# Attention megakernel: normalisation split between ScalarE and GpSimd, and the row maximum sent by its own DMA ahead of the score row

A Trainium2 kernel in raw Bass, reviewed for correctness before it was run.

## The reference

~~~python
import numpy as np
import jax
import jax.numpy as jnp
def _softmax(x, axis=-1):
    return jax.nn.softmax(x, axis=axis)
def _gelu(x):
    return jax.nn.gelu(x, approximate=True)
def _silu(x):
    return jax.nn.silu(x)
def _sigmoid(x):
    return jax.nn.sigmoid(x)
def _layernorm(x, axis=-1, eps=1e-05):
    m = jnp.mean(x, axis=axis, keepdims=True)
    v = jnp.var(x, axis=axis, keepdims=True)
    return (x - m) / jnp.sqrt(v + eps)
def _scatter_add(tgt, idx, src, axis=0):
    return tgt.at[idx].add(src)
def _segment_sum(src, seg, n):
    return jax.ops.segment_sum(src, seg, n)
kernel_name = 'mk_adj_preln_d2_adj_r2_321b0d'
def setup_inputs(seed: int=0):
    np.random.seed(seed)
    _w = jnp.asarray
    def _rec_inputs():
        import jax
        import jax.numpy as jnp
        _gk = jax.random.key(seed)
        x = -0.0002928 + 1 * jax.random.normal(jax.random.fold_in(_gk, 1), (8, 1024, 128), jnp.float32)
        _a = jax.random.bernoulli(jax.random.fold_in(_gk, 2), 0.015625, (8, 1024, 1024))
        adj = _a.astype(jnp.int32)
        return (x, adj)
    x, adj = _rec_inputs()
    def _L0_gnn_setup():
        import jax, jax.numpy as jnp
        import numpy as np
        IN_F = 128
        OUT_F = 128
        ALPHA = 0.2
        def _xavier(key, shape, gain=1.414):
            fan_in, fan_out = (shape[0], shape[1])
            limit = gain * np.sqrt(6.0 / (fan_in + fan_out))
            return jax.random.uniform(key, shape, jnp.float32, -limit, limit)
        key = jax.random.key(seed)
        k1, k2, k3, k4 = jax.random.split(key, 4)
        B, N = (8, 1024)
        h = jax.random.normal(k1, (B, N, IN_F), jnp.float32)
        adj = jax.random.randint(k2, (B, N, N), 0, 2, jnp.int32)
        W = _xavier(k3, (IN_F, OUT_F))
        a = _xavier(k4, (2 * OUT_F, 1))
        return {'h': h, 'adj': adj, 'W': W, 'a': a}
    _L0_gnn_all = _L0_gnn_setup()
    _L0_gnn_in = {k: v for k, v in _L0_gnn_all.items() if k in ('W', 'a')}
    del _L0_gnn_all
    def _L1_gnn_setup():
        import jax, jax.numpy as jnp
        import numpy as np
        NEG_INF = -1000000000.0
        LEAKY_SLOPE = 0.2
        key = jax.random.key(seed)
        k1, k2, k3, k4 = jax.random.split(key, 4)
        B, N, D_in, D_out = (8, 1024, 128, 128)
        x = jax.random.normal(k1, (B, N, D_in), dtype=jnp.float32)
        adj_matrix = jax.random.randint(k2, (B, N, N), 0, 2, dtype=jnp.int32)
        W = jax.random.normal(k3, (D_out, D_in), dtype=jnp.float32) / np.sqrt(D_in)
        a = jax.random.normal(k4, (1, 2 * D_out), dtype=jnp.float32) / np.sqrt(2 * D_out)
        return {'x': x, 'adj_matrix': adj_matrix, 'W': W, 'a': a}
    _L1_gnn_all = _L1_gnn_setup()
    _L1_gnn_in = {k: v for k, v in _L1_gnn_all.items() if k in ('W', 'a')}
    del _L1_gnn_all
    return {'x': x, 'adj': adj, 'L0_gnn_W': _L0_gnn_in['W'], 'L0_gnn_a': _L0_gnn_in['a'], 'L1_gnn_W': _L1_gnn_in['W'], 'L1_gnn_a': _L1_gnn_in['a']}
def reference(x, adj, L0_gnn_W, L0_gnn_a, L1_gnn_W, L1_gnn_a):
    import jax
    import jax.numpy as jnp
    def _L0_gnn_ref(h, adj, W, a):
        import jax, jax.numpy as jnp
        import numpy as np
        IN_F = 128
        OUT_F = 128
        ALPHA = 0.2
        def _xavier(key, shape, gain=1.414):
            fan_in, fan_out = (shape[0], shape[1])
            limit = gain * np.sqrt(6.0 / (fan_in + fan_out))
            return jax.random.uniform(key, shape, jnp.float32, -limit, limit)
        Wh = jnp.einsum('bni,io->bno', h, W)
        a1 = a[:OUT_F, 0]
        a2 = a[OUT_F:, 0]
        e1 = Wh @ a1
        e2 = Wh @ a2
        e = e1[:, :, None] + e2[:, None, :]
        e = jnp.where(e > 0, e, ALPHA * e)
        neg = jnp.float32(-9000000000000000.0)
        scores = jnp.where(adj > 0, e, neg)
        attention = jax.nn.softmax(scores, axis=2)
        h_prime = jnp.einsum('bnm,bmo->bno', attention, Wh)
        return jax.nn.elu(h_prime)
    def _L1_gnn_ref(x, adj_matrix, W, a):
        import jax, jax.numpy as jnp
        import numpy as np
        NEG_INF = -1000000000.0
        LEAKY_SLOPE = 0.2
        h = jnp.einsum('bnd,od->bno', x, W)
        D = h.shape[-1]
        a_left, a_right = (a[0, :D], a[0, D:])
        e = (h @ a_left)[:, :, None] + (h @ a_right)[:, None, :]
        e = jnp.where(e > 0, e, LEAKY_SLOPE * e)
        e = jnp.where(adj_matrix == 0, NEG_INF, e)
        alpha = jax.nn.softmax(e, axis=-1)
        return jnp.einsum('bij,bjd->bid', alpha, h)
    h = jnp.maximum(_layernorm(x, axis=-1), 0.0)
    x = x + _L0_gnn_ref(h, adj, L0_gnn_W, L0_gnn_a)
    h = jnp.maximum(_layernorm(x, axis=-1), 0.0)
    x = x + _L1_gnn_ref(h, adj, L1_gnn_W, L1_gnn_a)
    return x
_drawn_inputs = setup_inputs
def setup_inputs(seed=0):
    import zlib
    import numpy as np
    out = dict(_drawn_inputs(seed))
    spreads = {}
    factors = {}
    for name, (base, spread) in spreads.items():
        noise = np.random.default_rng([zlib.crc32(name.encode()), seed]).standard_normal(out[name].shape)
        drawn = base * np.exp(spread * noise) if base else spread * noise
        out[name] = jnp.asarray(drawn.astype(out[name].dtype))
    for name, factor in factors.items():
        out[name] = (out[name] * factor).astype(out[name].dtype)
    return out
~~~

## The kernel before

This version passed the check below.

Parts that the change does not touch are left out, as marked.

~~~python
from contextlib import ExitStack
import concourse.bass as bass
from concourse import mybir
P = 128
F32 = mybir.dt.float32
I32 = mybir.dt.int32
ALU = mybir.AluOpType
ACT = mybir.ActivationFunctionType
AX_X = mybir.AxisListType.X
SLOPE = 0.2
EPS = 1e-5
EMPTY = 2.0 ** -112
Q_SCALE = 2.0 ** 80
def gat_two_layers(nc, x, adj, w0, w0t, a0, w1, w1t, a1, r_rows, out):
    B, T, _, N = adj.shape
    D = x.shape[2]
    C = D + 1
    E = D + 2
    BANK = 512
    NB = 3
    HALF = T // 2
    ADJ_SLOTS = 3
    LAST = 2 * B - 1
    LAST_SPLIT = T // 2
    WARM = (16, 4)
    EARLY_STATS = (1, 5, T)
    FIRST_PARTS = [(0, 1), (1, 2), (2, 4), (4, 6), (6, 8)]
    DRAIN = 2
    POOL_TILE = T
    bank_of = [(i // NB, i % NB) for i in range(T)]
    tiles_in = [NB, NB, T - 2 * NB]
    stages = [(l, b) for l in range(2) for b in range(B)]
    stage_of = {lb: n for n, lb in enumerate(stages)}
    SPREAD = (1,)
    last_parts = [(0, 3), (3, 5), (5, 6), (6, 7), (7, 8)]
    xv = x.rearrange("b (p t) d -> b p (t d)", t=T)
    ov = out.rearrange("b (p t) d -> b p (t d)", t=T)
    with ExitStack() as ctx:
        def sb(name, shape, dt=F32):
            return ctx.enter_context(nc.sbuf_tensor(name, shape, dt))
        def ps(name, shape):
            return ctx.enter_context(nc.psum_tensor(name, shape, F32))
        def sem(name):
            return ctx.enter_context(nc.semaphore(name))
# ... lines 45 to 64 left out
        q_rstd = sb("q_rstd", [P, T])
        xn = sb("xn", [P, T, D])
        hT = sb("hT", [P, T * P])
        hsums = sb("hsums", [P, 2, P])
        u_sums = sb("u_sums", [2, C])
        wh = sb("wh", [P, 2, T, C])
        ecol = sb("ecol", [P, T, 2])
        e_pair = sb("e_pair", [P, 2, T + 1])
        e_row = e_pair[:, 0, :]
        e2 = e_pair[:, 1, 0:T]
        emax = sb("emax", [P, 1])
        cmax = sb("cmax", [P, 1])
        zrow = sb("zrow", [P, T])
        from_max = sb("from_max", [P, T])
        sqr = sb("sqr", [P, 2, 3, T])
        row_r = sb("row_r", [P, 2, N])
        ROW = N + P
        in_row = sb("in_row", [P, ROW + 2 * C])
        row_parts = in_row[:, 0:ROW].rearrange("q (p t) -> q t p", t=T + 1)
        u_rows = in_row[:, ROW:ROW + 2 * C].rearrange("p (s c) -> p s c", s=2)
        uniform = sb("uniform", [P, 2, C])
        pbuf = sb("pbuf", [P, T, N])
        accs = sb("accs", [P, T, C])
        rec = sb("rec", [P, T])
        ex = sb("ex", [P, T, D])
        hp = accs[:, :, 0:D]
        acc = ps("acc", [P, NB, BANK])
        prj = ps("prj", [P, NB, BANK])
        tp = ps("tp", [P, 2 * BANK])
        HSUM0 = acc[:, NB - 1, 384:512]
        ROW0 = acc[:, 1, 0:P]
        WA = (prj[:, 0, 0:2], acc[:, 1, 0:2])
        UPAIR = tp[0:2, BANK:BANK + D]
        row_mem = nc.dram_tensor("row_mem", (ROW + 2 * C,), F32, kind="Internal").ap()
        TURNED = (tp[:, 0:2 * P], tp[:, BANK:BANK + 2 * P], acc[:, 1, 0:2 * P], acc[:, 2, 0:2 * P])
        USUM = prj[:, NB - 1, tiles_in[-1] * E:tiles_in[-1] * E + D]
        w_in = [sem(f"w_in{l}") for l in range(2)]
        x_half = sem("x_half")
        x_in = [sem(f"x_in{b}") for b in range(B)]
        adj_in = [[sem(f"adj_in{s}_{k}") for k in range(T // 2)] for s in range(ADJ_SLOTS)]
        out_stored = [sem(f"out_stored{b}") for b in range(B)]
        const_set = sem("const_set")
        sums_cleared = sem("sums_cleared")
        wa_done = [sem(f"wa_done{l}") for l in range(2)]
        wext_ready = [sem(f"wext_ready{l}") for l in range(2)]
        bn_half = sem("bn_half")
# ... lines 111 to 140 left out
        xn_ready = sem("xn_ready")
        tr_done = sem("tr_done")
        hT_ready = sem("hT_ready")
        prj_done = sem("prj_done")
        e_copied = sem("e_copied")
        wh_ready = sem("wh_ready")
        emax_ready = sem("emax_ready")
        emax_spread = sem("emax_spread")
        cmax_ready = sem("cmax_ready")
        z_ready = sem("z_ready")
        args_ready = sem("args_ready")
        sqr_ready = sem("sqr_ready")
        q_ready = sem("q_ready")
        row_added = sem("row_added")
        row_sorted = sem("row_sorted")
        r_written = sem("r_written")
        row_in = sem("row_in")
        p_ready = sem("p_ready")
        p_used = sem("p_used")
        acc_done = sem("acc_done")
        acc_copied = sem("acc_copied")
        rec_ready = sem("rec_ready")
        hp_ready = sem("hp_ready")
        hp_free = sem("hp_free")
        ex_ready = sem("ex_ready")
        elu_ready = sem("elu_ready")
        x1_ready = sem("x1_ready")
        seeded_last = sem("seeded_last")
        last_ready = sem("last_ready")
        def x_at(b):
            s = b * T * D
            return x_sb[:, s:s + T * D]
        def x3_at(b):
            return x_at(b).rearrange("p (t d) -> p t d", t=T)
        def adj_at(n, t):
            s = ((n % ADJ_SLOTS) * T + t) * N
            return adj_sb[:, s:s + N]
        def pool_round(m):
            return m if m < 2 else m - 1
        def spread_rows(m):
            return len([k for k in SPREAD if k < m])
        def loaded_rows(m):
            return len([k for k in range(1, m + 1) if k not in SPREAD])
        def e_copies(m):
            return 3 * m + 3 if m < 2 else 2 * m + 4
        def written(m):
            return loaded_rows(m) + (m - 1) // 2
        def hsum_of(n):
            return hsums[:, (n // 2) % 2, n % 2:n % 2 + 1]
        def uniform_of(e):
            return uniform[:, e, :] if e < 2 else u_rows[:, e % 2, :]
        def xn_before(m):
            return T * m - HALF
        block = ctx.enter_context(nc.Block())
        @block.sync
        def _(sp):
            def load_x(b):
                sp.dma_start(x_at(b), xv[b]).then_inc(x_in[b], 16)
            def load_adj(n, k):
                if n >= ADJ_SLOTS:
                    sp.wait_ge(p_ready, T * (n - ADJ_SLOTS) + 2 * k + 2)
                s = ((n % ADJ_SLOTS) * T + 2 * k) * N
                sp.dma_start(adj_sb[:, s:s + 2 * N].rearrange("p (t n) -> p t n", t=2),
                             adj[stages[n][1], 2 * k:2 * k + 2].rearrange("t p n -> p t n")
                             ).then_inc(adj_in[n % ADJ_SLOTS][k], 16)
            def load_row(m):
                k = loaded_rows(m)
                sp.wait_ge(emax_ready, m + 1)
                if k > 1:
                    sp.wait_ge(row_in, 16 * (k - 1))
                sp.dma_start(row_mem[0:ROW].rearrange("(p t) -> p t", t=T + 1),
                             e_row).then_inc(r_written, 16)
                if m % 2 == 1:
                    sp.wait_ge(u_copied, m // 2)
                    sp.dma_start(row_mem[ROW:ROW + 2 * C].rearrange("(s c) -> s c", s=2),
                                 u_sums[:, :]).then_inc(r_written, 16)
                sp.wait_ge(r_written, 16 * written(m))
                if k > 1:
                    sp.wait_ge(row_sorted, k - 1)
                sp.wait_ge(acc_copied, NB * (m - 1))
                if m % 2 == 0:
                    sp.dma_start(in_row[:, 0:ROW], row_mem[0:ROW].partition_broadcast(P)
                                 ).then_inc(row_in, 16)
                else:
                    sp.dma_start(in_row[:, :], row_mem.partition_broadcast(P)).then_inc(row_in, 16)
            def store(b):
                sp.wait_ge(hp_free, stage_of[1, b] + 1)
                sp.dma_start(ov[b], x_at(b)).then_inc(out_stored[b], 16)
            sp.dma_start(x_sb[:, 0:HALF * D], xv[0][:, 0:HALF * D]).then_inc(x_half, 16)
            sp.dma_start(w_tr[:, 0, :], w0t).then_inc(wa_in, 16)
            sp.dma_start(a_cols[:, 0, :], a0).then_inc(wa_in, 16)
            sp.dma_start(w_ext[:, 0, 0:D], w0).then_inc(w_in[0], 16)
            load_x(1)
            for k in range(2):
# ... lines 235 to 254 left out
            for k, (lo, hi) in enumerate(last_parts):
                sp.wait_ge(last_ready, k + 1)
                sp.dma_start(ov[B - 1][:, lo * D:hi * D],
                             x_at(B - 1)[:, lo * D:hi * D]).then_inc(out_stored[B - 1], 16)
            for b in range(B):
                sp.wait_ge(out_stored[b], 16 * (len(last_parts) if b == B - 1 else 1))
        @block.gpsimd
        def _(pool):
            def centre(m):
                pool.wait_ge(bn_done, m + 1)
                nc.gpsimd.tensor_tensor(mean2[:, :], stats[:, :, 1], stats[:, :, 4],
                                        ALU.add).then_inc(pool_halves, 1)
                pool.wait_ge(pool_halves, 3 * pool_round(m))
                nc.gpsimd.tensor_scalar(negmean[:, :], mean2[:, :], -0.5, None,
                                        ALU.mult).then_inc(pool_means, 1)
            def variance(m):
                k = pool_round(m)
                pool.wait_ge(bn_done, m + 1)
                nc.gpsimd.tensor_tensor(mdiff[:, :], stats[:, :, 1], stats[:, :, 4],
                                        ALU.subtract).then_inc(pool_halves, 1)
                nc.gpsimd.tensor_tensor(m2sum[:, :], stats[:, :, 2], stats[:, :, 5],
                                        ALU.add).then_inc(pool_halves, 1)
                pool.wait_ge(pool_halves, 3 * k + 2)
                nc.gpsimd.tensor_tensor(between[:, :], mdiff[:, :], mdiff[:, :],
                                        ALU.mult).then_inc(pool_means, 1)
                nc.gpsimd.tensor_scalar(m2sum[:, :], m2sum[:, :], D * EPS, 4.0 / D, ALU.add,
                                        ALU.mult).then_inc(pool_means, 1)
                pool.wait_ge(pool_means, 3 * k + 2)
                nc.gpsimd.tensor_tensor(vareps[:, :], m2sum[:, :], between[:, :],
                                        ALU.add).then_inc(vareps_ready, 1)
            def normaliser(m):
                pool.wait_ge(vareps_ready, m + 1)
                if m > 1:
                    pool.wait_ge(xn_ready, xn_before(m))
                nc.gpsimd.tensor_tensor(rstd[:, :], vareps[:, :], neg_half[:, :],
                                        ALU.pow).then_inc(rstd_ready, 1)
                pool.wait_ge(rstd_ready, m)
                nc.gpsimd.tensor_tensor(shift[:, :], negmean[:, :], rstd[:, :],
                                        ALU.mult).then_inc(shift_ready, 1)
            def scale_wh_pool(m):
                pool.wait_ge(q_known, m + 1)
                nc.gpsimd.tensor_scalar(wh[:, m % 2, :, D], sqr[:, m % 2, 1, :], Q_SCALE, None,
                                        ALU.mult).then_inc(q_ready, 1)
                pool.wait_ge(q_ready, m + 1)
                for t in range(POOL_TILE, T):
                    k, s = bank_of[t]
                    nc.gpsimd.tensor_scalar(wh[:, m % 2, t, 0:D], prj[:, k, s * E:s * E + D],
                                            wh[:, m % 2, t, D:C], None,
                                            ALU.mult).then_inc(wh_ready, 1)
            nc.gpsimd.memset(ident[:, :], 0.0).then_inc(const_set, 1)
            pool.wait_ge(const_set, 1)
            nc.gpsimd.affine_select(out=ident[:, :], in_=ident[:, :],
                                    compare_op=ALU.not_equal, fill=1.0, base=0,
                                    pattern=[[-1, P]], channel_multiplier=1).then_inc(const_set, 1)
            nc.gpsimd.memset(neg_half[:, :], -0.5).then_inc(const_set, 1)
            nc.gpsimd.memset(uniform[:, :, D:C], EMPTY * N).then_inc(const_set, 1)
            nc.gpsimd.memset(u_sums[:, D:C], EMPTY * N).then_inc(const_set, 1)
            nc.gpsimd.memset(hsums[:, :, :], 0.0).then_inc(sums_cleared, 1)
            pool.wait_ge(const_set, 5)
            variance(0)
            pool.wait_ge(std0_ready, 1)
            pool.wait_ge(xn_ready, HALF)
            pool.wait_ge(xn_dve, HALF)
            for m in range(1, LAST + 1):
                if m != 2:
                    centre(m)
                    variance(m)
                normaliser(m)
                if m > 2:
                    scale_wh_pool(m - 1)
            scale_wh_pool(LAST)
        @block.scalar
        def _(act):
            def centre_first():
                act.wait_ge(mean0_ready, 1)
                src = x3_at(0)
                for t in range(HALF):
                    nc.scalar.activation(xn[:, t, :], src[:, t, :], ACT.Relu,
                                         bias=negmean[:, t:t + 1]).then_inc(xn_ready, 1)
            def copy_wa(l):
                act.wait_ge(wa_done[l], 1)
                nc.scalar.activation(w_ext[:, l, D:E], WA[l], ACT.Copy).then_inc(wext_ready[l], 1)
            def copy_hT_first(k):
# ... lines 338 to 358 left out
            def scale_wh_first(tiles):
# ... lines 360 to 362 left out
                for t in tiles:
                    k, s = bank_of[t]
                    nc.scalar.activation(wh[:, 0, t, 0:D], prj[:, k, s * E:s * E + D], ACT.Copy,
                                         scale=q_rstd[:, t:t + 1]).then_inc(wh_ready, 1)
            def normalise(m, tiles=range(T)):
                if tiles[0] == 0:
                    act.wait_ge(tr_done, m)
                    act.wait_ge(shift_ready, m)
                    nc.scalar.activation(act_gate[:, :], shift[:, 0:1], ACT.Copy)
                src = x3_at(stages[m][1])
                for t in tiles:
                    nc.scalar.activation(xn[:, t, :], src[:, t, :], ACT.Identity,
                                         bias=shift[:, t:t + 1],
                                         scale=rstd[:, t:t + 1]).then_inc(xn_ready, 1)
            def copy_hT(m):
                act.wait_ge(tr_done, m + 1)
                if m // 2 == 2:
                    act.wait_ge(prj_done, 2)
# ... lines 381 to 384 left out
            def exps(m):
# ... lines 386 to 393 left out
                if m > 0:
                    act.wait_ge(q_known, m + 1)
                    nc.scalar.mul(wh[:, m % 2, :, D], sqr[:, m % 2, 1, :],
                                  Q_SCALE).then_inc(q_ready, 1)
            def exps_later(m):
                act.wait_ge(args_ready, m + 1)
                nc.scalar.activation(sqr[:, m % 2, 1, :], from_max[:, :], ACT.Exp,
                                     scale=SLOPE).then_inc(q_known, 1)
                nc.scalar.activation(sqr[:, m % 2, 0, :], from_max[:, :], ACT.Exp,
                                     scale=1.0 - SLOPE).then_inc(sqr_ready, 1)
            def scale_wh(m, tiles=range(T)):
                act.wait_ge(q_ready, m + 1)
                for t in tiles:
                    k, s = bank_of[t]
                    nc.scalar.activation(wh[:, m % 2, t, 0:D], prj[:, k, s * E:s * E + D],
                                         ACT.Copy,
                                         scale=wh[:, m % 2, t, D:C]).then_inc(wh_ready, 1)
            def copy_row(m):
                k = spread_rows(m)
                for h in range(2):
                    act.wait_ge(row_spread, 2 * k + h + 1)
                    cols = slice(h * (N // 2), (h + 1) * (N // 2))
                    nc.scalar.activation(row_r[:, m % 2, cols], tp[:, cols],
                                         ACT.Copy).then_inc(row_copied, 1)
            def make_row(m):
                k = loaded_rows(m)
                act.wait_ge(row_in, 16 * k)
                act.wait_ge(cmax_ready, m + 1)
                act.wait_ge(p_ready, T * (m - 1))
                nc.scalar.activation(row_r[:, m % 2, :].rearrange("q (t p) -> q t p", t=T),
                                     row_parts[:, 0:T, :], ACT.Relu,
                                     bias=cmax[:, 0:1]).then_inc(row_added, 1)
                act.wait_ge(row_added, k)
                nc.scalar.activation(row_r[:, m % 2, :], row_r[:, m % 2, :], ACT.Exp,
                                     scale=SLOPE - 1.0).then_inc(row_sorted, 1)
            def scale_accs(e):
                act.wait_ge(rec_ready, e + 1)
                for t in range(T):
                    op = nc.scalar.activation(hp[:, t, :], hp[:, t, :], ACT.Copy,
                                              scale=rec[:, t:t + 1])
                op.then_inc(hp_ready, 1)
            def elu_exp(e):
                l, b = stages[e]
                act.wait_ge(hp_ready, e + 1)
                if b > 0:
# ... lines 439 to 443 left out
            def seed_last():
                act.wait_ge(wh_ready, T * LAST + T)
                act.wait_ge(e_copied, e_copies(LAST))
                act.wait_ge(row_in, 16 * loaded_rows(LAST))
                for k in range(len(last_parts) - NB):
                    nc.scalar.activation(prj[:, k, 0:C], uniform_of(LAST), ACT.Copy).then_inc(seeded_last, 1)
            half = slice(HALF * D, T * D)
            nc.scalar.dma_start(x_sb[:, half], xv[0][:, half]).then_inc(x_in[0], 16)
# ... lines 452 to 473 left out
            scale_wh_first(range(T - 1, T))
            normalise(2, range(6))
            exps(1)
            normalise(2, range(6, T))
            copy_row(1)
            scale_wh(1)
            copy_hT(2)
            for n in range(1, LAST + 1):
                elu = stages[n - 1][0] == 0
                if n == LAST:
                    seed_last()
                scale_accs(n - 1)
                if n < LAST:
                    if elu:
                        elu_exp(n - 1)
                    if n + 2 <= LAST:
                        normalise(n + 2)
                    exps_later(n + 1)
                    make_row(n + 1)
                    scale_wh(n + 1, range(POOL_TILE))
                if n + 2 <= LAST:
                    copy_hT(n + 2)
        @block.vector
        def _(dve):
            def means_first(lo, hi, k):
                nc.vector.tensor_tensor(mean2[:, lo:hi], stats[:, lo:hi, 1], stats[:, lo:hi, 4],
                                        ALU.add).then_inc(mean0_sum, 1)
                dve.wait_ge(mean0_sum, k + 1)
                nc.vector.tensor_scalar(negmean[:, lo:hi], mean2[:, lo:hi], -0.5, None,
                                        ALU.mult).then_inc(mean0_ready, 1)
            def statistics_first():
                src = x3_at(0)
                dve.wait_ge(x_half, 16)
                nc.vector.memset(gate[:, :], 0.0)
                for t in range(HALF):
                    st = nc.vector.bn_stats(stats[:, t, :], src[:, t, :])
                st.then_inc(bn_half, 1)
                dve.wait_ge(bn_half, 1)
# ... lines 512 to 520 left out
                for t in range(HALF, T):
                    nc.vector.tensor_scalar(xn[:, t, :], src[:, t, :], negmean[:, t:t + 1], 0.0,
                                            ALU.add, ALU.max).then_inc(xn_dve, 1)
            def statistics_second(tiles):
                src = x3_at(1)
# ... lines 526 to 545 left out
            def moments(m):
                dve.wait_ge(bn_done, m + 1)
                dve.wait_ge(shift_ready, m - 1)
                nc.vector.tensor_tensor(mdiff[:, :], stats[:, :, 1], stats[:, :, 4],
                                        ALU.subtract).then_inc(halves_done, 1)
                nc.vector.scalar_tensor_tensor(m2sum[:, :], stats[:, :, 2], D * EPS, stats[:, :, 5],
                                               ALU.add, ALU.add).then_inc(halves_done, 1)
                nc.vector.tensor_tensor(mean2[:, :], stats[:, :, 1], stats[:, :, 4],
                                        ALU.add).then_inc(halves_done, 1)
                dve.wait_ge(halves_done, 3)
                nc.vector.tensor_tensor(between[:, :], mdiff[:, :], mdiff[:, :],
                                        ALU.mult).then_inc(mean_ready, 1)
                nc.vector.tensor_scalar(negmean[:, :], mean2[:, :], -0.5, None,
                                        ALU.mult).then_inc(mean_ready, 1)
                dve.wait_ge(mean_ready, 2)
                nc.vector.scalar_tensor_tensor(vareps[:, :], m2sum[:, :], 4.0 / D, between[:, :],
                                               ALU.mult, ALU.add).then_inc(vareps_ready, 1)
            def copy_e_first():
                dve.wait_ge(prj_done, 1)
                dve.wait_ge(rstd0_ready, 1)
                for lo, hi, k0, k1 in ((0, 2 * NB, 0, 2), (2 * NB, T, 2, NB)):
# ... lines 567 to 569 left out
                    nc.vector.tensor_tensor(
                        ecol[:, lo:hi, :].rearrange("p (b s) e -> p b s e", b=k1 - k0), raw,
                        by.unsqueeze(3).to_broadcast([P, k1 - k0, w, 2]),
                        ALU.mult).then_inc(e_copied, 1)
                dve.wait_ge(e_copied, 2)
                nc.vector.tensor_reduce(emax[:, :], ecol[:, :, 1], AX_X, ALU.max).then_inc(emax_ready, 1)
            def uniform_first():
                dve.wait_ge(usum_done, 1)
                nc.vector.tensor_scalar(uniform[:, 0, 0:D], USUM, EMPTY, None,
                                        ALU.mult).then_inc(e_copied, 1)
            def copy_e(m):
                dve.wait_ge(prj_done, m + 1)
# ... lines 582 to 586 left out
                nc.vector.tensor_scalar(uniform[:, m, 0:D], USUM, EMPTY, None,
                                        ALU.mult).then_inc(e_copied, 1)
                dve.wait_ge(e_copied, e_copies(m))
                nc.vector.tensor_reduce(emax[:, :], ecol[:, :, 1], AX_X, ALU.max).then_inc(emax_ready, 1)
            def copy_e_later(m):
                dve.wait_ge(prj_done, m + 1)
# ... lines 593 to 599 left out
                nc.vector.tensor_reduce(e_row[:, T:T + 1], e2, AX_X,
                                        ALU.max).then_inc(emax_ready, 1)
            def copy_u(n):
                k = n // 2
                dve.wait_ge(upair_done, k)
                if k > 1:
                    dve.wait_ge(r_written, 16 * written(n - 1))
                nc.vector.tensor_scalar(u_sums[:, 0:D], UPAIR, EMPTY, None,
                                        ALU.mult).then_inc(u_copied, 1)
            def exp_args_first():
                dve.wait_ge(emax_spread, 1)
                nc.vector.tensor_reduce(cmax[:, :], tp[:, 0:P], AX_X, ALU.max).then_inc(cmax_ready, 1)
                dve.wait_ge(cmax_ready, 1)
                nc.vector.tensor_scalar(zrow[:, :], ecol[:, :, 0], cmax[:, 0:1], 0.0, ALU.add,
                                        ALU.max).then_inc(z_ready, 1)
                nc.vector.tensor_scalar(from_max[:, :], ecol[:, :, 1], cmax[:, 0:1], None,
                                        ALU.subtract).then_inc(args_ready, 1)
            def exp_args(m):
                dve.wait_ge(emax_spread, m + 1)
                nc.vector.tensor_reduce(cmax[:, :], tp[:, 0:P], AX_X, ALU.max).then_inc(cmax_ready, 1)
                dve.wait_ge(cmax_ready, m + 1)
                nc.vector.tensor_scalar(zrow[:, :], ecol[:, :, 0], cmax[:, 0:1], 0.0, ALU.add,
                                        ALU.max).then_inc(z_ready, 1)
                nc.vector.tensor_scalar(from_max[:, :], ecol[:, :, 1], cmax[:, 0:1], None,
                                        ALU.subtract).then_inc(args_ready, 1)
            def exp_args_later(m):
                dve.wait_ge(row_in, 16 * loaded_rows(m))
                nc.vector.tensor_reduce(cmax[:, :], row_parts[:, T, :], AX_X,
                                        ALU.max).then_inc(cmax_ready, 1)
                dve.wait_ge(cmax_ready, m + 1)
                nc.vector.tensor_scalar(from_max[:, :], e2, cmax[:, 0:1], None,
                                        ALU.subtract).then_inc(args_ready, 1)
            def masks_first():
                dve.wait_ge(adj_in[0][0], 16)
                dve.wait_ge(sqr_ready, 1)
                for q, (lo, hi) in enumerate(FIRST_PARTS):
                    cols = slice(lo * P, hi * P)
                    if lo in (0, 1, HALF):
                        dve.wait_ge(r_spread, (0, 1, HALF).index(lo) + 1)
                    nc.vector.scalar_tensor_tensor(
                        pbuf[:, 0, cols], ROW0 if lo == 0 else tp[:, cols], sqr[:, 0, 0, 0:1], adj_at(0, 0)[:, cols],
                        ALU.max, ALU.min).then_inc(p_part if hi < T else p_ready, 1)
                for h in range(2):
                    cols = slice(h * (N // 2), (h + 1) * (N // 2))
                    dve.wait_ge(row0_ready, h + 1)
                    nc.vector.scalar_tensor_tensor(
                        pbuf[:, 1, cols], row_r[:, 0, cols], sqr[:, 0, 0, 1:2],
                        adj_at(0, 1)[:, cols],
                        ALU.max, ALU.min).then_inc(p_part if h == 0 else p_ready, 1)
            def masks(n, tiles):
                for t in tiles:
                    dve.wait_ge(adj_in[n % ADJ_SLOTS][t // 2], 16 * (n // ADJ_SLOTS + 1))
                    if n == 0:
                        dve.wait_ge(row0_ready, 2)
                    elif t == 0:
# ... lines 655 to 657 left out
                        else:
                            dve.wait_ge(row_sorted, loaded_rows(n))
                    nc.vector.scalar_tensor_tensor(pbuf[:, t, :], row_r[:, n % 2, :],
                                                   sqr[:, n % 2, 0, t:t + 1], adj_at(n, t),
                                                   ALU.max, ALU.min).then_inc(p_ready, 1)
            def copy_acc(e, k):
                if k == 0 and e > 0:
                    dve.wait_ge(hp_free, e)
                if k == 0 and e > 1:
                    dve.wait_ge(row_in, 16 * loaded_rows(e + 1 - e % 2))
                dve.wait_ge(acc_done, NB * e + k + 1)
                w = tiles_in[k]
                nc.vector.tensor_tensor(
                    accs[:, k * NB:k * NB + w, :],
                    acc[:, k, 0:w * C].rearrange("p (s c) -> p s c", c=C),
                    uniform_of(e).unsqueeze(1).to_broadcast([P, w, C]),
                    ALU.add).then_inc(acc_copied, 1)
            def take_acc(e):
                for k in range(NB):
# ... lines 677 to 684 left out
            def add_x(b):
                e = stage_of[0, b]
                dve.wait_ge(hp_free, e + 1)
                nc.vector.tensor_tensor(x3_at(b), x3_at(b), ex[:, :, :],
                                        ALU.add).then_inc(x1_ready, 1)
            def add_hp(b):
                e = stage_of[1, b]
                dve.wait_ge(hp_ready, e + 1)
                nc.vector.tensor_tensor(x3_at(b), hp, x3_at(b), ALU.add).then_inc(hp_free, 1)
            def last():
                x_out = x3_at(B - 1)
                for k, (lo, hi) in enumerate(last_parts):
                    dve.wait_ge(acc_done, NB * LAST + k + 1)
                    w = hi - lo
                    if k < NB:
                        nc.vector.tensor_tensor(
                            accs[:, lo:hi, :],
                            acc[:, k, 0:w * C].rearrange("p (s c) -> p s c", c=C),
                            uniform_of(LAST).unsqueeze(1).to_broadcast([P, w, C]),
                            ALU.add).then_inc(acc_copied, 1)
                        dve.wait_ge(acc_copied, NB * LAST + k + 1)
                        sums, den = accs[:, lo:hi, 0:D], accs[:, lo:hi, D]
# ... lines 707 to 717 left out
            statistics_second(range(EARLY_STATS[0]))
            dve.wait_ge(tr_done, 1)
            nc.vector.tensor_copy(hT[:, 6 * P:T * P], TURNED[3]).then_inc(hT_dve, 1)
            dve.wait_ge(std0_ready, 1)
# ... lines 722 to 727 left out
            nc.vector.scalar_tensor_tensor(q_rstd[:, :], sqr[:, 0, 1, :], Q_SCALE, rstd0[:, :],
                                           ALU.mult, ALU.mult).then_inc(q_rstd_ready, 1)
            nc.vector.tensor_scalar(wh[:, 0, :, D], sqr[:, 0, 1, :], Q_SCALE, None,
                                    ALU.mult).then_inc(q_ready, 1)
            masks_first()
            masks(0, (2,))
# ... lines 734 to 736 left out
            moments(2)
            masks(0, (4, 5))
            copy_e(1)
            masks(0, (6,))
            exp_args(1)
            masks(0, (7,))
            statistics(3)
            for n in range(1, LAST):
                l, b = stages[n - 1]
                masks(n, range(DRAIN))
                take_acc(n - 1)
                copy_e_later(n + 1)
                if n % 2 == 0:
                    copy_u(n)
                masks(n, range(DRAIN, 6))
                if l == 0:
                    add_elu(b)
                    masks(n, (6,))
                    add_x(b)
                    exp_args_later(n + 1)
                    masks(n, (7,))
                else:
                    add_hp(b)
                    masks(n, (6,))
                    exp_args_later(n + 1)
                    masks(n, (7,))
                if n + 3 <= LAST:
                    statistics(n + 3)
            masks(LAST, range(DRAIN))
            take_acc(LAST - 1)
            masks(LAST, range(DRAIN, 5))
            add_hp(B - 2)
            masks(LAST, (5, 6, 7))
            last()
        @block.tensor
        def _(pe):
            def keep_warm(count):
                for _ in range(count):
# ... lines 775 to 782 left out
            def turn(t):
                return nc.tensor.transpose(tp[:, t * P:(t + 1) * P], xn[:, t, :], ident[:, :])
            def turn_pair(k):
                for t in (2 * k, 2 * k + 1):
                    if t < HALF:
                        pe.wait_ge(xn_ready, t + 1)
                    else:
                        pe.wait_ge(xn_dve, t - HALF + 1)
                    mm = nc.tensor.transpose(TURNED[k][:, (t % 2) * P:(t % 2 + 1) * P], xn[:, t, :],
                                             ident[:, :])
                mm.then_inc(tr_pair if k < 3 else tr_done, 1)
            def transposes(m):
                if m == 1:
                    pe.wait_ge(p_ready, 1)
                    pe.wait_ge(row0_ready, 2)
                elif m - 1 in SPREAD:
                    pe.wait_ge(row_copied, 2 * spread_rows(m))
                pe.wait_ge(xn_ready, xn_before(m + 1))
                if m > 3:
                    pe.wait_ge(u_copied, (m - 2) // 2)
                for t in range(T):
                    mm = turn(t)
                mm.then_inc(tr_done, 1)
            def project_first(tiles):
                if tiles[0] == 0:
                    pe.wait_ge(w_in[0], 16)
                    pe.wait_ge(wext_ready[0], 1)
                for t in tiles:
                    k, s = bank_of[t]
                    if t < HALF:
                        pe.wait_ge(hT_pair, t // 2 + 1)
# ... lines 814 to 835 left out
            def project(m):
                l = stages[m][0]
                pe.wait_ge(hT_ready, m + 1)
                pe.wait_ge(wh_ready, T * m)
                if m == 1:
                    pe.wait_ge(e_copied, 3)
# ... lines 842 to 887 left out
            def attend(n, tiles):
                for t in tiles:
                    if n == 0:
                        pe.wait_ge(q_ready, 1)
                        pe.wait_ge(wh_ready, t + 1)
                    elif t == 0:
                        pe.wait_ge(wh_ready, T * n + T)
                    in_parts = n == 0 and t < 2
                    if not in_parts:
# ... lines 897 to 970 left out
def kernel(x, adj, L0_gnn_W, L0_gnn_a, L1_gnn_W, L1_gnn_a):
# ... lines 972 to 986 left out
    for name, a in ins.items():
        a = np.ascontiguousarray(a)
        arrays[f"in_{name}"] = a
        aps.append(nc.dram_tensor(f"in_{name}", a.shape, mybir.dt.from_np(a.dtype),
                                  kind="ExternalInput").ap())
    r_rows = nc.dram_tensor("r_rows", (t, P), F32, kind="Internal").ap()
    res = nc.dram_tensor("out_x", x.shape, F32, kind="ExternalOutput").ap()
# ... lines 994 to 997 left out
~~~

## The change

The change shortens the per-stage critical path of a hand-synchronised two-layer graph-attention kernel. GpSimd takes tiles 5 to 7 of the layer-norm scaling from stage 3 on, while ScalarE keeps tiles 0 to 4. The per-partition maximum of e2 goes through its own small DRAM buffer and broadcast, so the exponent arguments no longer wait for the full score row. With the arguments ready earlier, half of the `wh` scaling moves ahead of `make_row`, and `exp_args_later` moves ahead of the last mask tiles.

~~~diff
--- before.py
+++ after.py
@@ -25,9 +25,9 @@
     WARM = (16, 4)
     EARLY_STATS = (1, 5, T)
     FIRST_PARTS = [(0, 1), (1, 2), (2, 4), (4, 6), (6, 8)]
     DRAIN = 2
-    POOL_TILE = T
+    POOL_TILE = 5
     bank_of = [(i // NB, i % NB) for i in range(T)]
     tiles_in = [NB, NB, T - 2 * NB]
     stages = [(l, b) for l in range(2) for b in range(B)]
     stage_of = {lb: n for n, lb in enumerate(stages)}
@@ -77,12 +77,12 @@
         zrow = sb("zrow", [P, T])
         from_max = sb("from_max", [P, T])
         sqr = sb("sqr", [P, 2, 3, T])
         row_r = sb("row_r", [P, 2, N])
-        ROW = N + P
-        in_row = sb("in_row", [P, ROW + 2 * C])
-        row_parts = in_row[:, 0:ROW].rearrange("q (p t) -> q t p", t=T + 1)
-        u_rows = in_row[:, ROW:ROW + 2 * C].rearrange("p (s c) -> p s c", s=2)
+        in_emax = sb("in_emax", [P, P])
+        in_row = sb("in_row", [P, N + 2 * C])
+        row_by_node = in_row[:, 0:N]
+        u_rows = in_row[:, N:N + 2 * C].rearrange("p (s c) -> p s c", s=2)
         uniform = sb("uniform", [P, 2, C])
         pbuf = sb("pbuf", [P, T, N])
         accs = sb("accs", [P, T, C])
         rec = sb("rec", [P, T])
@@ -94,9 +94,10 @@
         HSUM0 = acc[:, NB - 1, 384:512]
         ROW0 = acc[:, 1, 0:P]
         WA = (prj[:, 0, 0:2], acc[:, 1, 0:2])
         UPAIR = tp[0:2, BANK:BANK + D]
-        row_mem = nc.dram_tensor("row_mem", (ROW + 2 * C,), F32, kind="Internal").ap()
+        emax_mem = nc.dram_tensor("emax_mem", (P, 1), F32, kind="Internal").ap()
+        row_mem = nc.dram_tensor("row_mem", (N + 2 * C,), F32, kind="Internal").ap()
         TURNED = (tp[:, 0:2 * P], tp[:, BANK:BANK + 2 * P], acc[:, 1, 0:2 * P], acc[:, 2, 0:2 * P])
         USUM = prj[:, NB - 1, tiles_in[-1] * E:tiles_in[-1] * E + D]
         w_in = [sem(f"w_in{l}") for l in range(2)]
         x_half = sem("x_half")
@@ -154,8 +155,11 @@
         row_added = sem("row_added")
         row_sorted = sem("row_sorted")
         r_written = sem("r_written")
         row_in = sem("row_in")
+        emax_written = sem("emax_written")
+        emax_in = sem("emax_in")
+        xn_pool = sem("xn_pool")
         p_ready = sem("p_ready")
         p_used = sem("p_used")
         acc_done = sem("acc_done")
         acc_copied = sem("acc_copied")
@@ -189,9 +193,9 @@
             return hsums[:, (n // 2) % 2, n % 2:n % 2 + 1]
         def uniform_of(e):
             return uniform[:, e, :] if e < 2 else u_rows[:, e % 2, :]
         def xn_before(m):
-            return T * m - HALF
+            return T * min(m, 3) - HALF + POOL_TILE * max(m - 3, 0)
         block = ctx.enter_context(nc.Block())
         @block.sync
         def _(sp):
             def load_x(b):
@@ -206,21 +210,27 @@
             def load_row(m):
                 k = loaded_rows(m)
                 sp.wait_ge(emax_ready, m + 1)
                 if k > 1:
+                    sp.wait_ge(emax_in, 16 * (k - 1))
                     sp.wait_ge(row_in, 16 * (k - 1))
-                sp.dma_start(row_mem[0:ROW].rearrange("(p t) -> p t", t=T + 1),
-                             e_row).then_inc(r_written, 16)
+                sp.dma_start(emax_mem[:, :], e_row[:, T:T + 1]).then_inc(emax_written, 16)
+                sp.dma_start(row_mem[0:N].rearrange("(p t) -> p t", t=T),
+                             e_row[:, 0:T]).then_inc(r_written, 16)
                 if m % 2 == 1:
                     sp.wait_ge(u_copied, m // 2)
-                    sp.dma_start(row_mem[ROW:ROW + 2 * C].rearrange("(s c) -> s c", s=2),
+                    sp.dma_start(row_mem[N:N + 2 * C].rearrange("(s c) -> s c", s=2),
                                  u_sums[:, :]).then_inc(r_written, 16)
+                sp.wait_ge(emax_written, 16 * k)
+                sp.wait_ge(cmax_ready, m)
+                sp.dma_start(in_emax[:, :], emax_mem.rearrange("p o -> (p o)").partition_broadcast(P)
+                             ).then_inc(emax_in, 16)
                 sp.wait_ge(r_written, 16 * written(m))
                 if k > 1:
                     sp.wait_ge(row_sorted, k - 1)
                 sp.wait_ge(acc_copied, NB * (m - 1))
                 if m % 2 == 0:
-                    sp.dma_start(in_row[:, 0:ROW], row_mem[0:ROW].partition_broadcast(P)
+                    sp.dma_start(row_by_node, row_mem[0:N].partition_broadcast(P)
                                  ).then_inc(row_in, 16)
                 else:
                     sp.dma_start(in_row[:, :], row_mem.partition_broadcast(P)).then_inc(row_in, 16)
             def store(b):
@@ -290,18 +300,20 @@
                                         ALU.pow).then_inc(rstd_ready, 1)
                 pool.wait_ge(rstd_ready, m)
                 nc.gpsimd.tensor_tensor(shift[:, :], negmean[:, :], rstd[:, :],
                                         ALU.mult).then_inc(shift_ready, 1)
-            def scale_wh_pool(m):
+            def normalise_pool(m):
+                pool.wait_ge(shift_ready, m)
+                pool.wait_ge(tr_done, m)
+                src = x3_at(stages[m][1])
+                for t in range(POOL_TILE, T):
+                    nc.gpsimd.tensor_scalar(xn[:, t, :], src[:, t, :], rstd[:, t:t + 1],
+                                            shift[:, t:t + 1], ALU.mult,
+                                            ALU.add).then_inc(xn_pool, 1)
+            def last_column(m):
                 pool.wait_ge(q_known, m + 1)
                 nc.gpsimd.tensor_scalar(wh[:, m % 2, :, D], sqr[:, m % 2, 1, :], Q_SCALE, None,
                                         ALU.mult).then_inc(q_ready, 1)
-                pool.wait_ge(q_ready, m + 1)
-                for t in range(POOL_TILE, T):
-                    k, s = bank_of[t]
-                    nc.gpsimd.tensor_scalar(wh[:, m % 2, t, 0:D], prj[:, k, s * E:s * E + D],
-                                            wh[:, m % 2, t, D:C], None,
-                                            ALU.mult).then_inc(wh_ready, 1)
             nc.gpsimd.memset(ident[:, :], 0.0).then_inc(const_set, 1)
             pool.wait_ge(const_set, 1)
             nc.gpsimd.affine_select(out=ident[:, :], in_=ident[:, :],
                                     compare_op=ALU.not_equal, fill=1.0, base=0,
@@ -320,10 +332,11 @@
                     centre(m)
                     variance(m)
                 normaliser(m)
                 if m > 2:
-                    scale_wh_pool(m - 1)
-            scale_wh_pool(LAST)
+                    normalise_pool(m)
+                    last_column(m - 1)
+            last_column(LAST)
         @block.scalar
         def _(act):
             def centre_first():
                 act.wait_ge(mean0_ready, 1)
@@ -420,9 +433,10 @@
                 act.wait_ge(row_in, 16 * k)
                 act.wait_ge(cmax_ready, m + 1)
                 act.wait_ge(p_ready, T * (m - 1))
                 nc.scalar.activation(row_r[:, m % 2, :].rearrange("q (t p) -> q t p", t=T),
-                                     row_parts[:, 0:T, :], ACT.Relu,
+                                     row_by_node[:, :].rearrange("q (p t) -> q t p", t=T),
+                                     ACT.Relu,
                                      bias=cmax[:, 0:1]).then_inc(row_added, 1)
                 act.wait_ge(row_added, k)
                 nc.scalar.activation(row_r[:, m % 2, :], row_r[:, m % 2, :], ACT.Exp,
                                      scale=SLOPE - 1.0).then_inc(row_sorted, 1)
@@ -486,12 +500,13 @@
                 if n < LAST:
                     if elu:
                         elu_exp(n - 1)
                     if n + 2 <= LAST:
-                        normalise(n + 2)
+                        normalise(n + 2, range(POOL_TILE))
                     exps_later(n + 1)
+                    scale_wh(n + 1, range(T // 2))
                     make_row(n + 1)
-                    scale_wh(n + 1, range(POOL_TILE))
+                    scale_wh(n + 1, range(T // 2, T))
                 if n + 2 <= LAST:
                     copy_hT(n + 2)
         @block.vector
         def _(dve):
@@ -622,10 +637,10 @@
                                         ALU.max).then_inc(z_ready, 1)
                 nc.vector.tensor_scalar(from_max[:, :], ecol[:, :, 1], cmax[:, 0:1], None,
                                         ALU.subtract).then_inc(args_ready, 1)
             def exp_args_later(m):
-                dve.wait_ge(row_in, 16 * loaded_rows(m))
-                nc.vector.tensor_reduce(cmax[:, :], row_parts[:, T, :], AX_X,
+                dve.wait_ge(emax_in, 16 * loaded_rows(m))
+                nc.vector.tensor_reduce(cmax[:, :], in_emax[:, :], AX_X,
                                         ALU.max).then_inc(cmax_ready, 1)
                 dve.wait_ge(cmax_ready, m + 1)
                 nc.vector.tensor_scalar(from_max[:, :], e2, cmax[:, 0:1], None,
                                         ALU.subtract).then_inc(args_ready, 1)
@@ -750,17 +765,16 @@
                     copy_u(n)
                 masks(n, range(DRAIN, 6))
                 if l == 0:
                     add_elu(b)
+                    exp_args_later(n + 1)
                     masks(n, (6,))
                     add_x(b)
-                    exp_args_later(n + 1)
                     masks(n, (7,))
                 else:
                     add_hp(b)
-                    masks(n, (6,))
                     exp_args_later(n + 1)
-                    masks(n, (7,))
+                    masks(n, (6, 7))
                 if n + 3 <= LAST:
                     statistics(n + 3)
             masks(LAST, range(DRAIN))
             take_acc(LAST - 1)
@@ -791,8 +805,10 @@
                     mm = nc.tensor.transpose(TURNED[k][:, (t % 2) * P:(t % 2 + 1) * P], xn[:, t, :],
                                              ident[:, :])
                 mm.then_inc(tr_pair if k < 3 else tr_done, 1)
             def transposes(m):
+                if m > 2:
+                    pe.wait_ge(xn_pool, (T - POOL_TILE) * (m - 2))
                 if m == 1:
                     pe.wait_ge(p_ready, 1)
                     pe.wait_ge(row0_ready, 2)
                 elif m - 1 in SPREAD:
~~~

## The check

The check is the build for the chip, then a run in the instruction-level simulator with its race detector on. The run must end, and the outputs must be finite and agree with the reference within bounds. The ways it can end:

A. it passes
B. a data race: two accesses to the same memory (SBUF, PSUM or DRAM) that nothing orders, a PSUM bank conflict among them
C. a semaphore race: a wait that different increments can meet, or an increment or clear that is not ordered with a wait and can change what the wait sees
D. deadlock or hang: instructions wait on each other for ever, whether the build finds the cycle, the simulator stops, or the run times out
E. NaN or inf turns up in an output or on the way
F. wrong values: finite, but they differ from the reference by more than the check allows
G. a read of memory that was never written or still holds another tile's data, or an access out of bounds
H. the build refuses the kernel: no space, an operand or instruction that the hardware rules do not allow, or a check of the builder such as low-precision accumulation
I. the chip stops the program with an error

## The review, before the run

**Lost ordering through `exp_args_later`.** This is the riskiest part. The function used to wait on `row_in`, which SP issues only after `acc_copied`. It now waits on `emax_in`, which is issued earlier, so everything that leaned on the old wait needs another guard.
- `wh[:, m % 2, :, D]` is overwritten by `last_column(m)`, and `wh[..., 0:D]` by the earlier `scale_wh`. Both must follow attend(m-2). In loop n = m-1 the DVE runs `take_acc(n - 1)`, which waits on `acc_done` for stage m-2, before `exp_args_later(m)`. The chain `args_ready`, `q_known`, `q_ready` therefore still follows attend(m-2).
- `e_row[:, 0:T]` is rewritten by `copy_e_later(m+1)` while the row DMA could be reading it. `masks(m, range(DRAIN))` comes first and waits on `row_sorted`, hence `row_in(m)`, hence `r_written`. Column T is covered by `emax_in`, which follows `emax_written`.
- `cmax` and `from_max` have their old readers in `make_row(m-1)` and `exps_later(m-1)`. Both precede `row_sorted`, which `masks(m-1, 0)` awaits from m = 3 on (at m = 2 the reader is `exps(1)`, which precedes the `row_copied` that `masks(1, 0)` awaits).
- `sqr` of stage m-2 was last read by masks(m-2), which is earlier in DVE order.
- `u_rows` for `last()` is covered by `copy_acc(14, 0)`, which waits on `row_in` for row 15.

**New buffers.** `emax_mem` is rewritten only after `emax_in` reaches 16(k-1). `in_emax` is rewritten only after `cmax_ready` reaches m. `cmax_ready` is m once stage m-1 has reduced, so that count is exact. Each new DMA semaphore has one transfer in flight.

**Layout.** `row_mem[p*8+t]` holds `e_row[p,t]`. The view `"q (p t) -> q t p"` matches the output view `"q (t p) -> q t p"`. The odd-stage transfer is N+2C on both sides. The even stage writes only `0:N`, and `u_rows` is first read after row 3 has landed.

**Counts.**
- `xn_ready` is 4, 12, 20 after stages 0, 1, 2, then grows by 5. `xn_before(3)` = 24-4 = 20 and `xn_before(4)` = 25.
- `xn_pool` grows by 3 from stage 3, and the wait `(T - POOL_TILE) * (m - 2)` is 3 at m=3 and 39 at m=15.
- `q_ready` gains one per stage. `wh_ready` gains 4+4 = 8.

**GpSimd tiles.** The write of `xn` waits on `tr_done` m, and PE waits on `xn_pool`. x is ordered by `bn_done`, and later writes of x follow the attention of that stage (in the last stage part by part, each after its own `acc_done`). The formula x·rstd+shift matches ScalarE's Identity, and the relu is not part of either normalisation. No PSUM operand is involved, which the Trainium skill's page "GPSIMD Engine Reference" forbids for this engine.

`rstd` and `shift` are rewritten by `normaliser(m)` after GpSimd's own reads in stage m-1, and `xn_ready` covers only ScalarE's reads. In between, GpSimd waits on `pool_halves`, `pool_means` and `vareps_ready` from instructions that come after those reads. Each core also handles the same partitions in both. The old code shows the same pattern for `negmean` between stages 2 and 3. This place deserves the least trust, because it relies on completion order within one engine.

**Deadlock.** `normalise_pool(m)` needs `shift_ready` m and `tr_done` m, which ScalarE's `normalise(m)` needs anyway before `exps_later(m-1)`. The `emax_in` DMA needs a subset of what `row_in` needed, apart from `cmax_ready` m, which is already met by then. Moving `exp_args_later` ahead of mask 6 could matter if SP sat in `load_adj` first. Those waits count masks of the stage `ADJ_SLOTS` before the one being loaded, and the ones SP meets before `load_row` are already done in earlier DVE trips. `make_row` does not feed the `q_ready` that `scale_wh` now awaits before it.

**PSUM.** The earlier `scale_wh` half reads `prj` after `copy_e_later`, and `project` of the next stage waits for all of `wh_ready`.

**Build.** SBUF use is unchanged: N+P+2C is only split into two tensors. Three more semaphores fit easily. The two pointer scalars are both fp32. No remaining visible line uses `ROW` or `row_parts`.

Chances: A 86%, B 6%, C 1%, D 3%, E 0.5%, F 1%, G 0.5%, H 1.5%, I 0.5%.

Forecast: A

## The result

The version passed the check. It also gave the right result on a Trainium2 chip.

## An earlier try

An earlier version of this change failed with a data race:

~~~text
RaceCondition: Single-core race (core 0)
WRITE(e_pair) without proper synchronization with prior op READ(e_pair) that updates r_written to 16, but this WRITE only waited on r_written >= 0. The prior op is SDMA packets on HWDGE queue of SP (qSPDynamicHW) engines 0,1,2,3,4,5,6,7,8,9,10,11,12,13,14,15 (#18 on engine 0).
Prior Instruction I-70 :  SP DMACopy out=[dt.float32@row_mem_set:[[8, 128], [1, 8]]] in=[dt.float32@e_pair_set:[[18, 128], [1, 8]]] queue=qSPDynamicHW mode=Copy oob_is_err=True cce_op=AluOpType.bypass single_packet=False ant_dge_precooked=True  update:S[r_written]+=16
Current Instruction I-1607 : DVE TensorCopy wait:S[prj_done]>=3 out=[dt.float32@e_pair_set:[[18, 128], [1, 6], [9, 2]]] in=[dt.float32@prj_set+128:[[1536, 128], [512, 2], [130, 3], [1, 2]]]  update:S[e_copied]++1
~~~

From that version to this one:

~~~diff
--- before.py
+++ after.py
@@ -203,18 +203,19 @@
             def load_adj(n, k):
                 if n >= ADJ_SLOTS:
                     sp.wait_ge(p_ready, T * (n - ADJ_SLOTS) + 2 * k + 2)
                 s = ((n % ADJ_SLOTS) * T + 2 * k) * N
                 sp.dma_start(adj_sb[:, s:s + 2 * N].rearrange("p (t n) -> p t n", t=2),
                              adj[stages[n][1], 2 * k:2 * k + 2].rearrange("t p n -> p t n")
                              ).then_inc(adj_in[n % ADJ_SLOTS][k], 16)
             def load_row(m):
                 k = loaded_rows(m)
+                sp.wait_ge(emax_ready, m + 1)
                 if k > 1:
                     sp.wait_ge(emax_in, 16 * (k - 1))
                     sp.wait_ge(row_in, 16 * (k - 1))
                 sp.dma_start(emax_mem[:, :], e_row[:, T:T + 1]).then_inc(emax_written, 16)
                 sp.dma_start(row_mem[0:N].rearrange("(p t) -> p t", t=T),
                              e_row[:, 0:T]).then_inc(r_written, 16)
                 if m % 2 == 1:
                     sp.wait_ge(u_copied, m // 2)
                     sp.dma_start(row_mem[N:N + 2 * C].rearrange("(s c) -> s c", s=2),
@@ -494,19 +495,19 @@
             for n in range(1, LAST + 1):
                 elu = stages[n - 1][0] == 0
                 if n == LAST:
                     seed_last()
                 scale_accs(n - 1)
                 if n < LAST:
                     if elu:
                         elu_exp(n - 1)
                     if n + 2 <= LAST:
-                        normalise(n + 2)
+                        normalise(n + 2, range(POOL_TILE))
                     exps_later(n + 1)
                     scale_wh(n + 1, range(T // 2))
                     make_row(n + 1)
                     scale_wh(n + 1, range(T // 2, T))
                 if n + 2 <= LAST:
                     copy_hT(n + 2)
         @block.vector
         def _(dve):
             def means_first(lo, hi, k):
~~~

## Why

**Row DMA against `e_pair`; the earlier try decides.** In the try that failed, `load_row` had no wait on `emax_ready`. `SPREAD` is `(1,)`, so `loaded_rows(2)` is 1 and the `k > 1` waits are skipped on the first call. Nothing in `load_row` then held back the DMA from `e_row[:, 0:T]`.

The report fits this. The prior read takes `r_written` to 16, its first increment. The write waits on `prj_done` at 3, which is m + 1 for m = 2, so it is the copy into `e_pair` for stage 2. The DMA ran before the values it was meant to carry.

In this version `sp.wait_ge(emax_ready, m + 1)` stands first. The reduction in `copy_e_later` that raises `emax_ready` writes column T, which covers the column DMA. It reads `e2`, and the copy in the report fills both rows of `e_pair` at once, so with the reduction ordered after its copies (those lines are left out) the wait covers the row DMA too.

**The other side of `e_pair`.** `copy_e_later(m + 1)` runs in trip n = m, after `masks(m, range(DRAIN))`. That call waits on `row_sorted`, which follows `row_in`. `row_in` was issued after `sp.wait_ge(r_written, 16 * written(m))`, so the row DMA has finished reading. Column T is ordered by `emax_in`, issued after `sp.wait_ge(emax_written, 16 * k)`.

**`emax_mem` and `in_emax`.** `emax_mem` is written again only after `sp.wait_ge(emax_in, 16 * (k - 1))`. `in_emax` is refilled only after `sp.wait_ge(cmax_ready, m)`. Each stage raises `cmax_ready` once, so m means that stage m-1 has reduced. The earlier wait on `emax_ready` already implies that count, because the DVE itself waits for `cmax_ready` at m in `exp_args_later(m - 1)` before it reaches `copy_e_later(m)`. By the code, a lower threshold alone would not open a race here (not run).

That wait cannot block. DVE reaches `exp_args_later(m - 1)` in trip m-2 (for m = 2 it is `exp_args(1)`, before the loop) and `copy_e_later(m)` in trip m-1. SP already waits on the later one.

**The earlier start of the exponent arguments.** `exp_args_later(m)` no longer implies that `row_in` has landed. In trip n = m-1, `take_acc(m - 2)` stands before it, so attention of stage m-2 has ended before `args_ready`, `q_known` and `q_ready` allow slot `m % 2` of `wh` to be rewritten. `make_row` keeps its own wait on `row_in`.

**The split of `xn`.** ScalarE raises `xn_ready` to 4, 12 and 20 after stages 0, 1 and 2, then by 5 a stage. `xn_before(3)` is 20 and `xn_before(4)` is 25. GpSimd raises `xn_pool` by 3 a stage from stage 3, and PE waits for `(T - POOL_TILE) * (m - 2)`. Both writers wait for `tr_done` at m, so the transposes of stage m-1 have read `xn`.

The earlier try also had `normalise(n + 2)` over all eight tiles. Two engines would then have written tiles 5 to 7. After stage 3 `xn_ready` would stand at 28, so the wait of 30 for stage 4 would be met by two of its tiles. The report names only the `e_pair` race. This slip alone was not run.

**Layout.** `row_mem` now holds eight values per partition, `p * 8 + t`. `make_row` reads it as `"q (p t) -> q t p"`, which matches its output view.

**What is not settled.** Two things changed between the try and this version, and the tool text speaks for one. `rstd` is rewritten by `normaliser(m)` with no explicit wait on `xn_pool` for GpSimd's own earlier reads. The run accepts this, but no run isolates what protects it. Several lines on SP, DVE and PE are left out, and for those the pass stands in for an argument.

## On a chip

The version also gave the right result on a Trainium2 chip, so little is left open; that run does not prove every timing. The Trainium skill's "GPSIMD Engine Reference" says that consecutive Pool instructions are no barrier between the Q7 cores. By the code, `normaliser` and `normalise_pool` touch `rstd` and `shift` on the same partitions in both, so each core meets only its own data.

## The review in hindsight

The forecast was right. The step that decided it was following what the old `row_in` wait in `exp_args_later` had also protected, and finding another guard for each: `take_acc` for `wh`, `row_sorted` for `e_row`, `copy_acc` for `u_rows`. The counts for `xn_ready`, `xn_pool` and `cmax_ready` were worked out and hold.

There is one real gap. For `e_row` the review asks only about the rewrite: "`e_row[:, 0:T]` is rewritten by `copy_e_later(m+1)` while the row DMA could be reading it." It never says what makes the row DMA and the new column DMA come after `copy_e_later(m)`. The line is `sp.wait_ge(emax_ready, m + 1)`, and the earlier try failed for want of it.

The place it trusted least, the rewrite of `rstd`, did not fail.

## What to carry to other kernels

When a DMA is split in two or moved earlier, check both sides of its source buffer: the wait that puts it after the producer, and the wait that keeps the next writer off until it has read. Look hardest at the first call, where guards such as `if k > 1` are skipped and a missing producer wait has nothing behind it. When part of a tile loop moves to another engine, change the old engine's range, its semaphore totals and the consumer's waits together.
